# A change to a kernel

A Trainium2 kernel in raw Bass. Each change is traced through the code before it is run; then its result is given, and at the end why.

## The inputs

From the reference program:

~~~python
kernel_name = 'mk_xattn_seq_d2_seqx_r8_9d7c83'
~~~

The reference program's inputs, by name, type and shape:

~~~text
x: float32 [32, 64, 128]
ctx_768: float32 [32, 64, 96]
L0_xattn_Wq1: float32 [128, 1024]
L0_xattn_Wk1: float32 [128, 1024]
L0_xattn_Wv1: float32 [128, 1024]
L0_xattn_Wo1: float32 [1024, 128]
L0_xattn_bo1: float32 [128]
L0_xattn_Wq2: float32 [128, 1024]
L0_xattn_Wk2: float32 [96, 1024]
L0_xattn_Wv2: float32 [96, 1024]
L0_xattn_Wo2: float32 [1024, 128]
L0_xattn_bo2: float32 [128]
L0_xattn_Wp: float32 [128, 1024]
L0_xattn_bp: float32 [1024]
L0_xattn_Wf: float32 [512, 128]
L0_xattn_bf: float32 [128]
L0_xattn_g1: float32 [128]
L0_xattn_b1: float32 [128]
L0_xattn_g2: float32 [128]
L0_xattn_b2: float32 [128]
L0_xattn_g3: float32 [128]
L0_xattn_b3: float32 [128]
L1_xattn_Wq: float32 [128, 128]
L1_xattn_bq: float32 [128]
L1_xattn_Wk: float32 [96, 128]
L1_xattn_bk: float32 [128]
L1_xattn_Wv: float32 [96, 128]
L1_xattn_bv: float32 [128]
L1_xattn_Wo: float32 [128, 128]
L1_xattn_bo: float32 [128]
L1_xattn_ln_g: float32 [128]
L1_xattn_ln_b: float32 [128]
L1_xattn_W1: float32 [128, 512]
L1_xattn_b1: float32 [512]
L1_xattn_W2: float32 [512, 128]
L1_xattn_b2: float32 [128]
~~~

## The kernel

This version passes the check below. Parts that the changes do not touch are left out, as marked.

~~~python
import concourse.bass as bass
from concourse import mybir
from contextlib import ExitStack
F32 = mybir.dt.float32
F32R = mybir.dt.float32r
ACT = mybir.ActivationFunctionType
ALU = mybir.AluOpType
AX = mybir.AxisListType
B, N, D, C = 32, 64, 128, 96
H, DH = 16, 64
H1 = D // H
FF = 4 * D
EPS = 1e-5
ROWS = 128
TILES = B * N // ROWS
T = 2
GB = T * ROWS // N
GR = T * ROWS
GROUPS = TILES // T
PAIRS = H // 2
BANK = 512
SELF, CROSS, GEGLU, CROSS2, FFN = range(5)
# ... lines 23 to 27 left out
        return (7,) if g == 0 else (1, 7)
    return (1,)
def copiers(kind, p, g, i):
# ... lines 31 to 37 stand in the diff
        return 1, 0
    return 0, 1
class Step:
    def __init__(self, phase, first, turn=None, turns=1):
        self.phase, self.first, self.turn, self.turns = phase, first, turn, turns
        self.parity = first % 2
    def ahead(self, k):
        if self.first + k < GROUPS:
            return Step(self.phase, self.first + k, self.turn, self.turns)
        assert self.turn is None
        return Step(self.phase + 1, self.first + k - GROUPS) if self.phase + 1 < PHASES else None
    def before(self):
        if self.first > 0:
            return Step(self.phase, self.first - 1, self.turn, self.turns)
        return Step(SELF, GROUPS - 1) if self.phase == CROSS else None
    def is_group(self, phase, first):
        return self.turn is None and self.phase == phase and self.first == first
    def at(self, scale, offset=0):
        if self.turn is None:
            return self.first * scale + offset
        return self.turn * (2 * scale) + (self.first * scale + offset)
class Counts:
# ... lines 60 to 74 left out
    def use(self, kind, p, g, i=0):
        self.tick("full", (kind, p, g, i))
        for name, n in zip(("act", "dve"), copiers("up1" if kind == "up" and p == FFN else kind, p, g, i)):
            self.tick(name, (kind, p, g, i), n)
        if kind != "av":
            self.uses.append((kind, p, g, i))
    def vals(self, p, g, which):
        for i in which:
            self.use("val", p, g, i)
    def x(self, p, g):
# ... lines 85 to 91 stand in the diff
        self.tick("normed", (p, g))
        if p != CROSS2:
            self.tick("high", (p, g))
            if (p, g) != (SELF, 0):
                self.tick("rest", (p, g))
        if p in WITH_CTX:
            self.tick(f"ctx{g % 2}", (p, g), 16)
            self.tick("ctx_turned", (p, g))
        self.use("x", p, g)
    def p(self, p, g, which=None):
        if p == CROSS2:
            self.qk(p, g)
            self.use("v", p, g)
            return
        kind = "proj" if p in (SELF, CROSS) else "up"
        for i in which or range(8 if kind == "proj" else 4):
            self.use(kind, p, g, i)
            if kind == "up" and p == GEGLU:
                self.tick("gelu", (p, g, i))
# ... lines 111 to 113 left out
    def group(self, p, g):
        self.start[("act", p, g)] = self.total["act"]
        self.start[("dve", p, g)] = self.total["dve"]
        self.start[("uses", p, g)] = len(self.uses)
        one, two = Step(p, g).ahead(1), Step(p, g).ahead(2)
# ... lines 119 to 139 stand in the diff
            last = one.phase != CROSS2
            if g > 0:
                for i in (2, 3):
                    self.use("pt", p, g - 1, i)
# ... lines 144 to 160 left out
            if last:
                for i in (2, 3):
                    self.use("pt", p, g, i)
                self.p(one.phase, one.first, (0, 1))
                self.x(two.phase, two.first)
# ... lines 166 to 172 stand in the diff
                self.x(two.phase, two.first)
            if one and one.phase == p:
                self.p(one.phase, one.first, (2, 3))
            self.use("down", p, g)
# ... lines 177 to 195 left out
    def at(self, name, step, *rest, kind=None):
        head = (name,) if kind is None else (name, kind)
        tail = rest if kind is None else (rest or (0,))
        return self.linear(lambda g: self.value[(*head, step.phase, g, *tail)], step)
    def start_of(self, name, step):
        return self.linear(lambda g: self.start[(name, step.phase, g)], step)
    def bank(self, kind, step, i=0):
        return self.uses.index((kind, step.phase, step.first, i)) % 3
def attention_blocks(nc, w, out):
    cnt = Counts()
    ctx = ExitStack()
    with ctx:
# ... lines 208 to 213 left out
        rows = sb("rows", [ROWS, TILES * D])
        rows2 = sb("rows2", [ROWS, TILES * D])
# ... lines 216 to 226 left out
        wf = sb("wf", [128, FF // 128, D])
        w2 = sb("w2", [128, FF // 128, D])
# ... lines 229 to 249 left out
        pr = [sb(f"pr{t}", [ROWS, H * N]) for t in range(T)]
        mx = sb("mx", [ROWS, T, H])
        sm = sb("sm", [ROWS, T, H])
        rc = sb("rc", [ROWS, T, H])
        pt = [sb(f"pt{t}", [128, PAIRS, ROWS]) for t in range(T)]
        ge = [sb(f"ge{n}", [128, GR]) for n in range(2)]
        hid = [sb(f"hid{n}", [128, FF // 128, GR]) for n in range(2)]
# ... lines 257 to 278 left out
        scp = ps("scp", [128, 4, BANK])
        stage = [ps(f"stage{n}", [128, BANK]) for n in range(3)]
        out0p = ps("out0p", [128, BANK])
        full = sem("stage_full")
# ... lines 283 to 286 left out
        shifted = sem("shifted")
# ... lines 288 to 290 left out
        probs = sem("probs")
        probs_dve = sem("probs_dve")
# ... lines 293 to 301 left out
        biased = sem("biased")
        summed2 = sem("summed2")
# ... lines 304 to 312 left out
        out_turned = sem("out_turned")
        out_copied = sem("out_copied")
        high_o = sem("high_o")
        rest_o = sem("rest_o")
        added = sem("added")
# ... lines 318 to 339 left out
        def row_slice(buf, step, t=0, n=1):
            return buf[:, bass.ds(step.at(T * D, t * D), n * D)]
        def each_group(eng, body, looks_far=False):
            for p in range(PHASES):
                if p in (SELF, CROSS):
# ... lines 345 to 357 stand in the diff
            return kind == "down" or (kind == "up" and step.first >= 1) or \
                (kind == "x" and (step.first < 2 if step.phase == CROSS2 else step.first >= 2 and step.phase in (GEGLU, FFN)))
        def home(kind, step, i=0):
# ... lines 361 to 371 stand in the diff
            starts = s.turn is None and s.first == GROUPS - 1 and s.phase in (CROSS, CROSS2)
            three = s.ahead(3) if starts or s.phase in (GEGLU, FFN) else None
            return three if three and three.phase in (GEGLU, FFN) else None
# ... lines 375 to 378 left out
        def halves(ap):
            return ap.rearrange("p (h n) -> p h n", n=N)
# ... lines 381 to 400 left out
        def _(sp):
# ... lines 402 to 437 left out
            def load_ctx(step):
                sp.dma_start(ctx_in[step.parity][:, :, :],
                             c[:, bass.ds(step.at(T), T), :]).then_inc(ctx_loaded[step.parity], 16)
            for p in WITH_CTX:
                for g in range(2):
                    if p == CROSS2:
                        sp.wait_ge(ctx_turned, cnt.at("ctx_turned", Step(CROSS, GROUPS - 2 + g)))
                    load_ctx(Step(p, g))
                with sp.Fori(0, GROUPS // 2 - 1) as turn:
                    for g in range(2):
                        sp.wait_ge(ctx_turned, cnt.at("ctx_turned", Step(p, g, turn, GROUPS // 2 - 1)))
                        load_ctx(Step(p, g + 2, turn, GROUPS // 2 - 1))
            o = out.rearrange("b n d -> (b n) d").rearrange("(t p) d -> p t d", p=ROWS)
            def store(step):
                sp.wait_ge(dve, cnt.at("dve", step, kind="down"))
                sp.dma_start(o[:, bass.ds(step.at(T), T), :],
                             row_slice(rows2, step, 0, T).rearrange("p (t d) -> p t d", d=D)).then_inc(stored, 16)
# ... lines 455 to 459 left out
            sp.wait_ge(stored, 16 * GROUPS)
        @block.tensor
        def _(pe):
            def stage_for(group, kind, step, i=0):
# ... lines 464 to 474 stand in the diff
                        pe.wait_ge(dve, cnt.start_of("dve", group))
                    if into < 3:
                        return bank
                elif group is None and n < 3:
                    return bank
                kind, p, g, i = cnt.uses[n - 3]
                turn, turns = (group.turn, group.turns) if group is not None else (None, 1)
                a, v = copiers("up1" if kind == "up" and p == FFN else kind, p, g, i)
                if a:
                    pe.wait_ge(act, cnt.at("act", Step(p, g, turn, turns), i, kind=kind))
                if v:
                    pe.wait_ge(dve, cnt.at("dve", Step(p, g, turn, turns), i, kind=kind))
                return bank
            def keep_warm(bank, n):
                for _ in range(n):
                    nc.tensor.matmul(bank[:, 0:128], ident[:, :], ident[:, :], start=True, stop=True)
            def three(dst, weights, moving, start=True):
# ... lines 492 to 495 left out
            def x_step(s, group):
                bank = stage_for(group, "x", s)
                pe.wait_ge(normed, cnt.at("normed", s))
                if s.phase in WITH_CTX:
                    pe.wait_ge(ctx_loaded[s.parity], cnt.at(f"ctx{s.parity}", s))
                    for t in range(T):
                        last = nc.tensor.transpose(bank[0:C, GR + t * ROWS:GR + (t + 1) * ROWS],
                                                   ctx_in[s.parity][:, t, :], ident[:, :])
                    last.then_inc(ctx_turned, 1)
                for t in range(T):
                    last = nc.tensor.transpose(bank[:, t * ROWS:(t + 1) * ROWS], xn[:, t, :], ident[:, :])
                last.then_inc(full, 1)
# ... lines 508 to 525 left out
            def p_step(s, group, which=range(4)):
# ... lines 527 to 561 left out
            def scores_step(s, t, pairs=range(PAIRS)):
                before = s.before()
# ... lines 564 to 578 left out
            def cross2_scores_step(s, before):
                if before is None:
                    pe.wait_ge(act, cnt.at("act", Step(CROSS2, 1), kind="x"))
                    pe.wait_ge(dve, cnt.at("dve", Step(GEGLU, GROUPS - 2), kind="down"))
                else:
                    pe.wait_ge(shifted, cnt.at("shifted", before, 1))
# ... lines 585 to 593 left out
            def val_step(s, which, group=None):
                k = kdim[s.phase]
                if s.is_group(SELF, 0):
                    pe.wait_ge(rest_self, 5)
                if s.is_group(CROSS, 0):
                    pe.wait_ge(rest_cross, 3)
                for u in which:
                    t, i = divmod(u, 2)
                    bank = stage_for(group or s, "val", s, u)
                    last = three(bank[:, :], [m[0:k, t * ROWS:(t + 1) * ROWS] for m in keys_of(s)],
                                 [m[0:k, :].rearrange("p (m i d) -> p m i d", i=2, d=2 * DH)[:, :, i, :]
# ... lines 605 to 618 stand in the diff
                                                   pr[t][:, a * 128:(a + 1) * 128], ident[:, :])
                    last.then_inc(turned, 1)
            def cross2_turn_step(s, t):
                for c in range(2):
# ... lines 623 to 631 left out
                    last.then_inc(full, 1)
            def av_step(s, t):
# ... lines 634 to 649 left out
            def out_step(s, i):
                before = s.before()
# ... lines 652 to 667 left out
            def out_turn_step(s):
                pe.wait_ge(out_copied, cnt.at("out_copied", s))
                for t in range(T):
                    last = nc.tensor.transpose(out0p[:, GR + t * D:GR + (t + 1) * D], outT[:, t * ROWS:(t + 1) * ROWS],
                                               ident[:, :])
                last.then_inc(out0, 1)
            def cross2_out_step(s, t):
                if t == 0:
                    pe.wait_ge(dve, cnt.at("dve", s, kind="v"))
                    if s.is_group(CROSS2, 0):
                        pe.wait_ge(dve, cnt.at("dve", Step(GEGLU, GROUPS - 1), kind="down"))
# ... lines 679 to 688 left out
            def at_step(s, group):
# ... lines 690 to 693 left out
                last.then_inc(full, 1)
            def wo_step(s, group):
                bank = stage_for(group, "wo", s)
                pe.wait_ge(act, cnt.at("act", s, kind="at"))
                for t in range(T):
# ... lines 699 to 709 stand in the diff
                    before = s.before()
                    turn_step(s, 0)
                    if before:
                        out_turn_step(before)
                    x_step(two, s)
# ... lines 715 to 727 stand in the diff
                    out_step(s, 0)
# ... lines 729 to 734 stand in the diff
                        val_step(one, (3,), s)
                elif s.phase == CROSS2:
                    before, last = s.before(), one.phase != CROSS2
                    if before:
# ... lines 739 to 765 left out
                else:
                    if one:
                        p_step(one, s, (0, 1))
                    if two:
# ... lines 770 to 783 stand in the diff
            keep_warm(out0p, WARM_UP)
            x_step(Step(SELF, 0), None)
            keep_warm(out0p, WARM_UP // 2)
# ... lines 787 to 795 left out
        def _(sc):
            def copy(dst, s):
                return nc.scalar.activation(dst, s, ACT.Copy)
            def x_step(s):
                x_turned_step(s)
                if s.phase != CROSS2:
                    x_high_step(s)
            def x_turned_step(s):
                sc.wait_ge(full, cnt.at("full", s, kind="x"))
# ... lines 805 to 816 left out
            def x_high_step(s):
                sc.wait_ge(act, cnt.at("act", s, kind="x"))
                last = copy(src[s.parity][0][:, :], xT[s.parity][:, :])
                if s.phase == CROSS:
                    last = copy(ctx_src[s.parity][0][:, :], cT[s.parity][:, :])
                last.then_inc(high, 1)
            def p_step(s, which=range(4)):
                par = s.parity
                if s.phase in (SELF, CROSS):
                    for i in which:
                        if i in proj_by_dve(s.phase, s.first):
                            continue
                        sc.wait_ge(full, cnt.at("full", s, i, kind="proj"))
                        copy(*proj_copy(s, i)).then_inc(act, 1)
                elif s.phase == CROSS2:
                    sc.wait_ge(full, cnt.at("full", s, kind="qk"))
# ... lines 833 to 836 left out
                else:
                    for i in which:
                        sc.wait_ge(full, cnt.at("full", s, i, kind="up"))
                        bank = home("up", s, i)
# ... lines 841 to 846 stand in the diff
                            nc.scalar.activation(hid[par][:, i, :], bank[:, 0:GR], ACT.Gelu,
                                                 bias=cols[:, BF1 + i:BF1 + i + 1]).then_inc(act, 1)
            def exp_step(s, t):
                sc.wait_ge(shifted, cnt.at("shifted", s, t))
                nc.scalar.activation(pr[t][:, :], pr[t][:, :], ACT.Exp, scale=scale[s.phase]).then_inc(exped, 1)
            def load_table(function):
                nc.scalar.activation(seen_act[:, :], ident[:, 0:1], function)
            def pt_step(s, t):
                sc.wait_ge(turned, cnt.at("turned", s, t, 0))
                copy(pt[t][:, 0:4, :], scp[:, 2 * t, :].rearrange("p (q n) -> p q n", q=4)).then_inc(pt_act, 1)
            def cross2_pt_step(s, t):
                for c in range(2):
                    sc.wait_ge(full, cnt.at("full", s, 2 * t + c, kind="pt"))
                    copy(pt[t][:, 4 * c:4 * c + 4, :],
                         home("pt", s, 2 * t + c)[:, :].rearrange("p (q n) -> p q n", q=4)).then_inc(act, 1)
            def val_step(s, which):
                for u in which:
                    sc.wait_ge(full, cnt.at("full", s, u, kind="val"))
                    for b in range(copiers("val", s.phase, s.first, u)[0]):
                        copy(*value_copy(s, u, b)).then_inc(act, 1)
            def av_step(s, t):
                for i in range(2):
                    sc.wait_ge(full, cnt.at("full", s, 2 * t + i, kind="av"))
                    copy(*av_copy(s, 2 * t + i)).then_inc(act, 1)
            def out_step(s):
                sc.wait_ge(out_turned, cnt.at("out_turned", s))
                copy(outT[:, :], out0p[:, 0:GR]).then_inc(out_copied, 1)
            def high_out_step(p):
                sc.wait_ge(loaded_w[p]["o"], 16)
                copy(wo_s[p][0], raw[p]["o"]).then_inc(high_o, 1)
            def high_step(p, key, signal, n=1, which=None):
                to = {"q": wq_s, "k": wk_s, "v": wv_s}[key][p][0]
                sc.wait_ge(loaded_w[p][key], 16)
                w = H * DH // n
                for c in which or range(n):
                    copy(to[:, c * w:(c + 1) * w], raw[p][key][:, c * w:(c + 1) * w]).then_inc(signal, 1)
# ... lines 883 to 901 stand in the diff
                        if s.is_group(SELF, first):
                            high_step(CROSS, key, high_cross)
                    if s.is_group(SELF, 6):
                        high_out_step(CROSS)
                    if s.is_group(CROSS, 0):
                        sc.wait_ge(loaded_ffn, 16 * 8)
                        copy(wp_s[0][:, :], wp[:, :]).then_inc(high_w, 1)
                    if s.is_group(CROSS, 1):
                        copy(w1_s[0][:, :], w1[:, :]).then_inc(high_w, 1)
                    exp_step(one, 0)
                    out_step(s)
# ... lines 913 to 920 stand in the diff
                        p_step(two, range(2, 8))
                        val_step(one, (3,))
                elif s.phase == CROSS2:
                    before, last = s.before(), one.phase != CROSS2
# ... lines 925 to 973 left out
        def _(ve):
            def rest_step(key, c, n):
                of = {"q": wq_s, "k": wk_s, "v": wv_s}[key][SELF]
                at = slice(c * (H * DH // n), (c + 1) * (H * DH // n))
                nc.vector.tensor_tensor(of[1][:, at], raw[SELF][key][:, at], of[0].bitcast(F32)[:, at],
                                        ALU.subtract).then_inc(rest_self, 1)
            def stats_step(s):
# ... lines 981 to 992 left out
            def norm_step(s, turned=None):
# ... lines 994 to 1005 left out
            def p_step(s, which=range(4)):
# ... lines 1007 to 1038 left out
            def cross2_max_step(s, t):
                ve.wait_ge(scores, cnt.at("scores", s))
                nc.vector.tensor_reduce(mx[:, t, :].rearrange("p (r h) -> p r h", h=4), quarters(t), AX.X, ALU.max)\
                    .then_inc(maxed, 1)
            def cross2_shift_step(s, t, before):
                if t == 1 and before:
                    ve.wait_ge(full, cnt.at("full", before, 3, kind="pt"))
                ve.wait_ge(maxed, cnt.at("max", s, t))
                nc.vector.tensor_tensor(pr[t][:, :].rearrange("p (r h n) -> p r h n", r=4, n=N), quarters(t),
                                        mx[:, t, :].rearrange("p (r h) -> p r h", h=4)[:, :, :, None]
                                        .to_broadcast([ROWS, 4, 4, N]), ALU.subtract).then_inc(shifted, 1)
            def cross2_norm_step(s):
                ve.wait_ge(out0, cnt.at("out0", s))
# ... lines 1052 to 1054 left out
                ve.wait_ge(normr, cnt.at("norm", s))
                nc.vector.tensor_tensor(att[:, :, :].rearrange("p t (h v) -> p (t h) v", v=H1), o[:, :, 0:H1],
                                        r.to_broadcast([ROWS, T * H, H1]), ALU.mult).then_inc(atted, 1)
            def sum_step(s, t):
                ve.wait_ge(exped, cnt.at("exp", s, t))
                nc.vector.tensor_reduce(sm[:, t, :], halves(pr[t][:, :]), AX.X, ALU.add).then_inc(summed, 1)
                ve.wait_ge(summed, cnt.at("sums", s, t))
# ... lines 1062 to 1069 stand in the diff
                        continue
                    ve.wait_ge(full, cnt.at("full", s, u, kind="val"))
                    nc.vector.tensor_copy(*value_copy(s, u, 1)).then_inc(dve, 1)
            def av_step(s, t):
                for i in range(2):
                    ve.wait_ge(act, cnt.at("act", s, 2 * t + i, kind="av"))
                    of, bank = av_copy(s, 2 * t + i)
                    nc.vector.tensor_tensor(ot_r[:, :, i, t, :], bank, of.bitcast(F32), ALU.subtract).then_inc(dve, 1)
            def pt_step(s, t):
                ve.wait_ge(turned, cnt.at("turned", s, t, 1))
                nc.vector.tensor_copy(pt[t][:, 4:8, :],
                                      scp[:, 2 * t + 1, :].rearrange("p (q n) -> p q n", q=4)).then_inc(pt_dve, 1)
            def out_step(s):
                ve.wait_ge(out0, cnt.at("out0", s))
                r = row_slice(rows, s, 0, T)
                nc.vector.tensor_tensor(r, out0p[:, GR:GR + T * D], r, ALU.add).then_inc(added, 1)
            def wo_step(s):
                ve.wait_ge(full, cnt.at("full", s, kind="wo"))
                bank = home("wo", s)
# ... lines 1089 to 1099 stand in the diff
                    pt_step(s, 0)
                    if before:
                        out_step(before)
                    pt_step(s, 1)
# ... lines 1104 to 1114 stand in the diff
                    if two.phase != GEGLU:
                        val_step(one, (1,))
                    max_step(one, 1)
                    shift_step(one, 1)
                    if two.phase != GEGLU:
# ... lines 1120 to 1132 stand in the diff
                        stats_step(two)
                    cross2_max_step(s, 0)
                    cross2_shift_step(s, 0, before)
                    if before:
# ... lines 1137 to 1150 left out
                else:
                    if two and two.phase != s.phase:
                        norm_step(two)
                    if s.phase == GEGLU:
                        p_step(one, (0,))
                    if three:
                        stats_step(three)
                    if s.phase == GEGLU:
# ... lines 1159 to 1172 stand in the diff
            ve.wait_ge(high_self, 1)
            rest_step("q", 0, 2)
            ve.wait_ge(high, cnt.at("high", Step(SELF, 0)))
            hp, rp = src[0]
            nc.vector.tensor_tensor(rp[:, :], xT[0][:, :], hp.bitcast(F32)[:, :], ALU.subtract).then_inc(rest_first, 1)
            ve.wait_ge(high_self, 2)
            rest_step("q", 1, 2)
            ve.wait_ge(loaded_rows[1], 16)
            stats_step(Step(SELF, 1))
            for c in range(2):
                ve.wait_ge(high_self, 3 + c)
                rest_step("k", c, 2)
            ve.wait_ge(loaded_w[SELF]["v"], 16)
            nc.vector.tensor_copy(wv_s[SELF][0][:, :], raw[SELF]["v"]).then_inc(high_v, 1)
            ve.wait_ge(loaded_rows[2], 16)
            stats_step(Step(SELF, 2))
            p_step(Step(SELF, 0), (7,))
            ve.wait_ge(high_v, 1)
# ... lines 1191 to 1202 left out
        def _(gp):
# ... lines 1204 to 1208 left out
            def rstd_step(s):
                gp.wait_ge(epsed, cnt.at("rstd", s))
                nc.gpsimd.tensor_tensor(rstd[s.parity][:, :], veps[s.parity][:, :], neghalf[:, :], ALU.pow)\
                    .then_inc(rooted, 1)
            def bias_step(s):
# ... lines 1214 to 1229 left out
            def rest_step(s):
                if s.phase == CROSS2:
                    return
                gp.wait_ge(high, cnt.at("high", s))
                hp, rp = src[s.parity]
                last = nc.gpsimd.tensor_tensor(rp[:, :], xT[s.parity][:, :], hp.bitcast(F32)[:, :], ALU.subtract)
                if s.phase == CROSS:
                    hp, rp = ctx_src[s.parity]
                    last = nc.gpsimd.tensor_tensor(rp[:, :], cT[s.parity][:, :], hp.bitcast(F32)[:, :], ALU.subtract)
                last.then_inc(rest, 1)
            def norm_step(s, turned):
                if turned:
                    gp.wait_ge(full, cnt.at("full", turned, kind="x"))
                gp.wait_ge(rooted, cnt.at("rstd", s))
                nc.gpsimd.tensor_tensor(xn[:, :, :], row_slice(rows, s, 0, T).rearrange("p (t d) -> p t d", t=T),
                                        mv[s.parity][:, :, 0:1].to_broadcast([ROWS, T, D]), ALU.subtract)                    .then_inc(centred, 1)
                gp.wait_ge(centred, cnt.at("centred", s))
                nc.gpsimd.tensor_tensor(xn[:, :, :], xn[:, :, :], rstd[s.parity][:, :, None].to_broadcast([ROWS, T, D]),
                                        ALU.mult).then_inc(normed, 1)
# ... lines 1249 to 1252 left out
                                        ALU.subtract).then_inc(rest_cross, 1)
            def out_weight_step(p):
                nc.gpsimd.tensor_tensor(wo_s[p][1], raw[p]["o"], wo_s[p][0].bitcast(F32), ALU.subtract)\
# ... lines 1256 to 1263 stand in the diff
                nc.gpsimd.tensor_tensor(rest_part[:, :], whole[:, :], high_part.bitcast(F32)[:, :],
                                        ALU.subtract).then_inc(rest_w, 1)
            def mask_step(s):
                gp.wait_ge(act, cnt.at("act", s, kind="qk"))
                nc.gpsimd.tensor_tensor(
                    masked_keys(s),
                    kT[s.parity][:, :].rearrange("p (b n) -> p b n", b=GB)[:, :, None, :].to_broadcast([D, GB, 4, N]),
                    fourmask[:, None, :, None].to_broadcast([D, GB, 4, N]), ALU.mult).then_inc(masked, 1)
            def rows_step(s, turned):
                if s.turn is None and s.first == 2:
                    gp.wait_ge(dve, cnt.at("dve", Step(GEGLU, GROUPS - 1), kind="down"))
                gp.wait_ge(full, cnt.at("full", turned, kind="x"))
                nc.gpsimd.tensor_copy(xn[:, :, :], row_slice(rows, s, 0, T).rearrange("p (t d) -> p t d", t=T))\
                    .then_inc(normed, 1)
            def group(s):
                one, two = s.ahead(1), s.ahead(2)
# ... lines 1280 to 1291 stand in the diff
                            weight_step(key, n + 1)
                    if s.is_group(SELF, 6):
                        gp.wait_ge(high_o, 2)
                        out_weight_step(CROSS)
                    for n in range(2):
                        if s.is_group(CROSS, n):
                            ffn_weight_step(n)
                    if s.is_group(CROSS, 1):
# ... lines 1300 to 1308 stand in the diff
                    if one and one.phase == CROSS2:
                        mask_step(one)
                    if three:
# ... lines 1312 to 1326 left out
            nc.gpsimd.affine_select(out=headmask[:, :], in_=headmask[:, :], compare_op=ALU.is_ge, fill=0.0, base=0,
                                    pattern=[[-H1, H]], channel_multiplier=1).then_inc(made_mask, 1)
            gp.wait_ge(made_mask, 2)
            nc.gpsimd.affine_select(out=headmask[:, :], in_=headmask[:, :], compare_op=ALU.is_ge, fill=0.0, base=H1 - 1,
                                    pattern=[[H1, H]], channel_multiplier=-1).then_inc(made_mask, 1)
# ... lines 1332 to 1368 left out
~~~

## The check

Each version is built for the chip and then run in the instruction-level simulator with its race detector on. The run must end, and the outputs must be finite and agree with the reference within bounds. A version can fail by a data race, a semaphore race, a deadlock, NaN or inf, wrong values, a read of memory that it has not written, or a refusal by the build. The simulator fills memory that was never written with NaN and refuses most reads of bytes that still belong to an earlier tile.

## Change 1, to the kernel above

~~~diff
--- before.py
+++ after.py
@@ -31,7 +31,7 @@
     if kind == "proj":
         return (0, 1) if i in proj_by_dve(p, g) else (1, 0)
     if kind == "val":
-        return (2, 0) if i == 2 or (p, g, i) == (SELF, 0, 0) else (1, 1)
+        return (2, 0) if i == 2 or (p, g, i) == (SELF, 0, 0) or ((p, g) == (CROSS, GROUPS - 1) and i) else (1, 1)
     if kind == "av":
         return 1, 1
     if kind in ("x", "qk", "at", "up1", "pt"):
@@ -85,7 +85,7 @@
         if p != CROSS2:
             for name in ("stats", "mean", "rstd", "biased"):
                 self.tick(name, (p, g))
-            if (p in (SELF, CROSS) and (p, g) != (SELF, 0)) or (p == GEGLU and g < 2):
+            if (p in (SELF, CROSS) and (p, g) != (SELF, 0)) or (p == GEGLU and g < 3):
                 self.tick("centred", (p, g))
             if p == FFN:
                 self.tick("summed2", (p, g))
@@ -119,21 +119,29 @@
         if p in (SELF, CROSS):
             for t in range(T):
                 self.turned(p, g, t)
-            self.x(two.phase, two.first)
-            for i in range(4):
-                self.use("av", p, g, i)
-            if one.phase != GEGLU:
+            if one.phase == GEGLU:
+                for t in range(T):
+                    self.p(GEGLU, 0, (2 + t,))
+                    for i in range(2):
+                        self.use("av", p, g, 2 * t + i)
+                self.p(GEGLU, 1, (0, 1))
+                self.x(GEGLU, 2)
+                self.use("down", GEGLU, 0)
+                self.p(GEGLU, 1, (2, 3))
+            else:
+                self.x(two.phase, two.first)
+                for i in range(4):
+                    self.use("av", p, g, i)
                 self.vals(one.phase, one.first, range(3))
                 for t in range(T):
                     self.softmax(one.phase, one.first, t)
-            if one.phase == GEGLU:
-                self.p(one.phase, one.first, (2, 3))
-            elif two.phase == GEGLU:
-                self.vals(one.phase, one.first, (3,))
-                self.p(two.phase, two.first, (0, 1))
-            else:
-                self.p(two.phase, two.first)
-                self.vals(one.phase, one.first, (3,))
+                if two.phase == GEGLU:
+                    self.vals(one.phase, one.first, (3,))
+                    self.x(GEGLU, 1)
+                    self.p(GEGLU, 0, (0, 1))
+                else:
+                    self.p(two.phase, two.first)
+                    self.vals(one.phase, one.first, (3,))
             for name in ("out_turned", "out_copied", "out0", "added"):
                 self.tick(name, (p, g))
         elif p == CROSS2:
@@ -166,7 +174,7 @@
                 self.use("at", p, g)
                 self.p(one.phase, one.first, (2, 3))
                 self.use("wo", p, g)
-        else:
+        elif (p, g) != (GEGLU, 0):
             if one:
                 self.p(one.phase, one.first, (0, 1))
             if two:
@@ -345,13 +353,16 @@
                     for g in range(GROUPS):
                         body(Step(p, g))
                     continue
-                lead, tail = (2 if p == CROSS2 else 0), (4 if looks_far and p in (GEGLU, FFN) else 2)
+                lead, tail = (2 if p in (GEGLU, CROSS2) else 0), (4 if looks_far and p in (GEGLU, FFN) else 2)
+                if looks_far and p == GEGLU:
+                    lead = GROUPS - tail
                 for g in range(lead):
                     body(Step(p, g))
                 turns = (GROUPS - tail - lead) // 2
-                with eng.Fori(0, turns) as turn:
-                    body(Step(p, lead, turn, turns))
-                    body(Step(p, lead + 1, turn, turns))
+                if turns:
+                    with eng.Fori(0, turns) as turn:
+                        body(Step(p, lead, turn, turns))
+                        body(Step(p, lead + 1, turn, turns))
                 for g in range(GROUPS - tail, GROUPS):
                     body(Step(p, g))
         def own_bank(kind, step):
@@ -361,11 +372,16 @@
             if not own_bank(kind, step):
                 return stage[cnt.bank(kind, step, i)]
             if kind == "down":
+                if step.is_group(GEGLU, 0):
+                    return out0p[:, GR:2 * GR]
                 if step.is_group(GEGLU, GROUPS - 1):
                     return out0p
                 return scp[:, 2 + step.parity, :]
             if kind == "x":
                 return scp[:, 1, :]
+            if step.phase == GEGLU:
+                a, b, c = (stage[cnt.bank("up", Step(GEGLU, 0), n)] for n in (1, 2, 3))
+                return (a, b, scp[:, 0, :], c)[i]
             end = (cnt.start[("uses", step.phase, 0)] - 1) % 3
             return (stage[(end + 1) % 3], stage[(end + 2) % 3], out0p, stage[end])[i]
         def far(s):
@@ -464,11 +480,16 @@
                 n = cnt.uses.index((kind, step.phase, step.first, i))
                 bank = home(kind, step, i)
                 if own_bank(kind, step):
-                    if kind == "up" and i == 3:
+                    if kind == "up" and step.is_group(GEGLU, 1):
+                        if i == 2:
+                            pe.wait_ge(dve, cnt.at("dve", Step(CROSS, GROUPS - 1), 0, kind="av"))
+                        else:
+                            pe.wait_ge(dve, cnt.at("dve", Step(GEGLU, 0), min(i + 1, 3), kind="up"))
+                    elif kind == "up" and i == 3:
                         pe.wait_ge(dve, cnt.start_of("dve", group))
+                    if kind == "x" and step.is_group(GEGLU, 2):
+                        pe.wait_ge(dve, cnt.at("dve", Step(CROSS, GROUPS - 1), 1, kind="av"))
                     return bank
-                if kind == "up" and i == 2 and step.is_group(GEGLU, 1):
-                    pe.wait_ge(added, cnt.at("added", Step(CROSS, GROUPS - 1)))
                 if group is not None and (group.phase in (GEGLU, FFN) or group.is_group(CROSS2, 0)):
                     into = n - cnt.start[("uses", group.phase, group.first)]
                     if into == 2 and cnt.uses[n - 3][0] != "down":
@@ -605,14 +626,14 @@
                                   for m in wv_s[s.phase]])
                     last.then_inc(full, 1)
             def turn_step(s, t):
-                if s.is_group(CROSS, GROUPS - 1):
-                    pe.wait_ge(shifted, cnt.at("shifted", s, t))
-                    keep_warm(scp[:, 2 * t, :], 5)
-                if s.is_group(CROSS, GROUPS - 1) and t == 1:
-                    pe.wait_ge(probs_dve, 1)
-                else:
+                last_group = s.is_group(CROSS, GROUPS - 1)
+                if not last_group:
                     pe.wait_ge(probs, cnt.at("probs", s, t))
                 for c in range(2):
+                    if last_group and c == 0:
+                        pe.wait_ge(probs_dve, t + 1)
+                    elif last_group:
+                        pe.wait_ge(probs, cnt.at("probs", s, t))
                     for q in range(4):
                         a = 4 * c + q
                         last = nc.tensor.transpose(scp[:, 2 * t + c, q * 128:(q + 1) * 128],
@@ -699,11 +720,43 @@
                     last = nc.tensor.matmul(bank[:, t * D:(t + 1) * D], attT[:, t * ROWS:(t + 1) * ROWS],
                                             wo1[:, :], start=True, stop=True)
                 last.then_inc(full, 1)
+            def down_step(s):
+                bank = home("down", s)
+                wd = wf if s.phase == GEGLU else w2
+                for t in range(T):
+                    for i in range(FF // 128):
+                        last = nc.tensor.matmul(bank[:, t * D:(t + 1) * D],
+                                                hid[s.parity][:, i, t * ROWS:(t + 1) * ROWS], wd[:, i, :],
+                                                start=(i == 0), stop=(i == FF // 128 - 1))
+                last.then_inc(full, 1)
+            def last_cross_group(s):
+                first, second, third = s.ahead(1), s.ahead(2), s.ahead(3)
+                out_turn_step(s.before())
+                turn_step(s, 0)
+                p_step(first, s, (2,))
+                av_step(s, 0)
+                turn_step(s, 1)
+                p_step(first, s, (3,))
+                av_step(s, 1)
+                p_step(second, s, (0, 1))
+                out_step(s, 0)
+                out_step(s, 1)
+                x_step(third, s)
+                pe.wait_ge(dve, cnt.at("dve", first, 3, kind="up"))
+                down_step(first)
+                p_step(second, s, (2, 3))
+                pe.wait_ge(dve, cnt.at("dve", first, kind="down"))
+                out_turn_step(s)
             def group(s):
                 one, two = s.ahead(1), s.ahead(2)
+                if s.is_group(CROSS, GROUPS - 1):
+                    last_cross_group(s)
+                    return
+                if s.is_group(GEGLU, 0):
+                    return
                 if s.phase in (GEGLU, FFN) or s.is_group(CROSS2, 0):
                     pe.wait_ge(act, cnt.start_of("act", s))
-                    pe.wait_ge(dve, cnt.start_of("dve", s) - 1)
+                    pe.wait_ge(dve, cnt.start_of("dve", s) - (0 if s.is_group(GEGLU, 1) else 1))
                 if s.phase in (SELF, CROSS):
                     if s.is_group(CROSS, 0):
                         pe.wait_ge(loaded_ffn, 16 * 8)
@@ -715,13 +768,6 @@
                     turn_step(s, 1)
                     av_step(s, 0)
                     av_step(s, 1)
-                    if one.phase == GEGLU:
-                        p_step(one, s, (2, 3))
-                        out_step(s, 0)
-                        out_step(s, 1)
-                        out_turn_step(s)
-                        pe.wait_ge(dve, cnt.at("dve", one, 3, kind="up"))
-                        return
                     val_step(one, range(3), s)
                     scores_step(one, 0)
                     scores_step(one, 1)
@@ -729,6 +775,7 @@
                     out_step(s, 1)
                     if two.phase == GEGLU:
                         val_step(one, (3,), s)
+                        x_step(s.ahead(3), s)
                         p_step(two, s, (0, 1))
                     else:
                         proj_step(two, s)
@@ -770,14 +817,7 @@
                         x_step(two, s)
                     if one and one.phase == s.phase:
                         p_step(one, s, (2, 3))
-                    bank = home("down", s)
-                    wd = wf if s.phase == GEGLU else w2
-                    for t in range(T):
-                        for i in range(FF // 128):
-                            last = nc.tensor.matmul(bank[:, t * D:(t + 1) * D],
-                                                    hid[s.parity][:, i, t * ROWS:(t + 1) * ROWS], wd[:, i, :],
-                                                    start=(i == 0), stop=(i == FF // 128 - 1))
-                    last.then_inc(full, 1)
+                    down_step(s)
                     if one and one.phase == CROSS2:
                         cross2_scores_step(one, None)
             pe.wait_ge(made_ident, 2)
@@ -841,6 +881,8 @@
                         if s.phase == GEGLU:
                             if i >= 2:
                                 sc.wait_ge(dve, cnt.at("dve", s, i - 2, kind="up"))
+                            elif s.is_group(GEGLU, 1):
+                                sc.wait_ge(dve, cnt.at("dve", Step(GEGLU, 0), i + 2, kind="up"))
                             nc.scalar.activation(ge[i % 2][:, :], bank[:, GR:2 * GR], ACT.Gelu,
                                                  bias=cols[:, BP + 4 + i:BP + 5 + i]).then_inc(gelued, 1)
                         else:
@@ -883,19 +925,36 @@
             def at_step(s):
                 sc.wait_ge(full, cnt.at("full", s, kind="at"))
                 copy(attT[:, :], home("at", s)[:, 0:GR]).then_inc(act, 1)
+            def last_cross_group(s):
+                first, second, third = s.ahead(1), s.ahead(2), s.ahead(3)
+                x_turned_step(second)
+                pt_step(s, 0)
+                load_table(ACT.Gelu)
+                p_step(first, (0, 1))
+                x_high_step(second)
+                pt_step(s, 1)
+                p_step(first, (2,))
+                av_step(s, 0)
+                p_step(first, (3,))
+                av_step(s, 1)
+                p_step(second, (0, 1))
+                out_step(s)
+                x_turned_step(third)
+                x_high_step(third)
+                p_step(second, (2, 3))
             def group(s):
                 one, two = s.ahead(1), s.ahead(2)
+                if s.is_group(CROSS, GROUPS - 1):
+                    last_cross_group(s)
+                    return
+                if s.is_group(GEGLU, 0):
+                    return
                 if s.phase in (SELF, CROSS):
                     pt_step(s, 0)
                     x_turned_step(two)
                     pt_step(s, 1)
                     av_step(s, 0)
                     av_step(s, 1)
-                    if one.phase == GEGLU:
-                        x_high_step(two)
-                        p_step(one, (2, 3))
-                        out_step(s)
-                        return
                     val_step(one, range(3))
                     x_high_step(two)
                     for key, first in (("q", 3), ("k", 4), ("v", 5)):
@@ -913,8 +972,6 @@
                     if two.phase == GEGLU:
                         val_step(one, (3,))
                         exp_step(one, 1)
-                        load_table(ACT.Gelu)
-                        p_step(two, (0, 1))
                     else:
                         p_step(two, range(2))
                         exp_step(one, 1)
@@ -1062,8 +1119,9 @@
                 nc.vector.reciprocal(rc[:, t, :], sm[:, t, :]).then_inc(recip, 1)
             def probs_step(s, t):
                 ve.wait_ge(recip, cnt.at("recip", s, t))
-                nc.vector.tensor_tensor(halves(pr[t][:, :]), halves(pr[t][:, :]),
-                                        rc[:, t, :, None].to_broadcast([ROWS, H, N]), ALU.mult).then_inc(probs_dve, 1)
+                p = halves(pr[t][:, 0:H // 2 * N])
+                nc.vector.tensor_tensor(p, p, rc[:, t, 0:H // 2, None].to_broadcast([ROWS, H // 2, N]), ALU.mult)\
+                    .then_inc(probs_dve, 1)
             def val_step(s, which):
                 for u in which:
                     if not copiers("val", s.phase, s.first, u)[1]:
@@ -1089,11 +1147,42 @@
                 nc.vector.tensor_tensor(row_slice(rows2, s, 0, T).rearrange("p (t d) -> p t d", t=T),
                                         bank[:, 0:GR].rearrange("p (t d) -> p t d", t=T),
                                         bias[:, None, BO3, :].to_broadcast([ROWS, T, D]), ALU.add).then_inc(dve, 1)
+            def down_step(s):
+                ve.wait_ge(full, cnt.at("full", s, kind="down"))
+                if s.phase == GEGLU:
+                    ve.wait_ge(biased, cnt.at("biased", s))
+                else:
+                    ve.wait_ge(summed2, cnt.at("summed2", s))
+                bank = home("down", s)
+                r = row_slice(rows if s.phase == GEGLU else rows2, s, 0, T)
+                nc.vector.tensor_tensor(r, bank[:, 0:GR], r, ALU.add).then_inc(dve, 1)
+            def last_cross_group(s):
+                first, second, third, fourth = (s.ahead(n) for n in range(1, 5))
+                pt_step(s, 0)
+                probs_step(s, 1)
+                out_step(s.before())
+                p_step(first, (0, 1))
+                pt_step(s, 1)
+                p_step(first, (2,))
+                av_step(s, 0)
+                p_step(first, (3,))
+                av_step(s, 1)
+                p_step(second, (0, 1))
+                stats_step(fourth)
+                down_step(first)
+                p_step(second, (2, 3))
+                norm_step(fourth, third)
+                out_step(s)
             def group(s):
                 one, two = s.ahead(1), s.ahead(2)
                 three = far(s)
+                if s.is_group(CROSS, GROUPS - 1):
+                    last_cross_group(s)
+                    return
+                if s.is_group(GEGLU, 0):
+                    return
                 if s.phase in (SELF, CROSS):
-                    three = s.ahead(3)
+                    three = s.ahead(4 if two.phase == GEGLU else 3)
                     if s.is_group(CROSS, 0):
                         ve.wait_ge(loaded_small, 16 * len(VECTORS))
                     before = s.before()
@@ -1104,11 +1193,6 @@
                     stats_step(three)
                     av_step(s, 0)
                     av_step(s, 1)
-                    if one.phase == GEGLU:
-                        p_step(one, (2, 3))
-                        out_step(s)
-                        norm_step(three, two)
-                        return
                     val_step(one, (0,))
                     max_step(one, 0)
                     shift_step(one, 0)
@@ -1120,13 +1204,12 @@
                         p_step(two, (1,))
                     sum_step(one, 0)
                     if two.phase == GEGLU:
-                        val_step(one, (1,))
+                        probs_step(one, 0)
                     sum_step(one, 1)
-                    if two.phase == GEGLU:
-                        probs_step(one, 1)
-                    val_step(one, (3,))
-                    if two.phase == GEGLU:
-                        p_step(two, (0, 1))
+                    if two.phase != GEGLU:
+                        val_step(one, (3,))
+                    if three.is_group(GEGLU, 0):
+                        stats_step(s.ahead(4))
                 elif s.phase == CROSS2:
                     before, last = s.before(), one.phase != CROSS2
                     if two.phase == FFN:
@@ -1159,14 +1242,7 @@
                         p_step(one, (1, 2, 3))
                     if three:
                         norm_step(three, two)
-                    ve.wait_ge(full, cnt.at("full", s, kind="down"))
-                    if s.phase == GEGLU:
-                        ve.wait_ge(biased, cnt.at("biased", s))
-                    else:
-                        ve.wait_ge(summed2, cnt.at("summed2", s))
-                    bank = home("down", s)
-                    r = row_slice(rows if s.phase == GEGLU else rows2, s, 0, T)
-                    nc.vector.tensor_tensor(r, bank[:, 0:GR], r, ALU.add).then_inc(dve, 1)
+                    down_step(s)
             ve.wait_ge(loaded_rows[0], 16)
             stats_step(Step(SELF, 0))
             norm_step(Step(SELF, 0))
@@ -1256,8 +1332,10 @@
                     .then_inc(rest_o, 1)
             def probs_step(s, t):
                 gp.wait_ge(recip, cnt.at("recip", s, t))
-                nc.gpsimd.tensor_tensor(halves(pr[t][:, :]), halves(pr[t][:, :]),
-                                        rc[:, t, :, None].to_broadcast([ROWS, H, N]), ALU.mult).then_inc(probs, 1)
+                h = H // 2 if s.is_group(CROSS, GROUPS - 1) else 0
+                p = halves(pr[t][:, h * N:])
+                nc.gpsimd.tensor_tensor(p, p, rc[:, t, h:, None].to_broadcast([ROWS, H - h, N]), ALU.mult)\
+                    .then_inc(probs, 1)
             def ffn_weight_step(n):
                 whole, (high_part, rest_part) = ((wp, wp_s), (w1, w1_s))[n]
                 gp.wait_ge(high_w, n + 1)
@@ -1280,12 +1358,15 @@
                 three = far(s)
                 if s.phase == CROSS2 and two.phase == FFN:
                     rstd_step(two)
-                if s.phase in (SELF, CROSS):
+                if s.is_group(CROSS, GROUPS - 1):
+                    rest_step(two)
+                    rstd_step(three)
+                    norm_step(three, two)
+                elif s.phase in (SELF, CROSS):
                     three = s.ahead(3)
                     rstd_step(three)
-                    if one.phase != GEGLU:
-                        norm_step(three, two)
-                        bias_step(three)
+                    norm_step(three, two)
+                    bias_step(three)
                     rest_step(two)
                     for n, (key, first) in enumerate((("q", 3), ("k", 4), ("v", 5))):
                         if s.is_group(SELF, first):
@@ -1300,9 +1381,8 @@
                         gp.wait_ge(loaded_ffn, 16 * 8)
                         nc.gpsimd.tensor_copy(wv1_by_parity[:, :, :, :],
                                               wv1[:, :].rearrange("p (a e d) -> p e a d", e=2, d=H1)).then_inc(made_wv, 1)
-                    if one.phase != GEGLU:
-                        for t in range(1 if two.phase == GEGLU else T):
-                            probs_step(one, t)
+                    for t in range(T):
+                        probs_step(one, t)
                 else:
                     if s.phase == CROSS2 and two.phase == CROSS2:
                         rows_step(two, one)
~~~

### Trace

1. Hunks, in order.
 - `copiers`: values 1 to 3 of (CROSS,7) become (2,0).
 - `x`: `centred` ticks for GEGLU 0 to 2.
 - `group` counts: new order around CROSS,6 and CROSS,7; GEGLU,0 is empty.
 - `each_group`: GEGLU lead 2; far-looking engines unroll all 8 groups.
 - `home`: down(GEGLU,0) goes to `out0p[:, GR:2*GR]`; GEGLU ups go to three stage banks plus `scp` bank 0.
 - `stage_for`: new waits for up(GEGLU,1) and x(GEGLU,2).
 - `turn_step`, PE, ACT and DVE `last_cross_group`, and `ge` waits.
 - Probabilities of CROSS,7 split between DVE (columns 0-511 of `pr[t]`) and GpSimd (columns 512-1023).
 - `stats_step` runs further ahead; GpSimd normalises GEGLU,2.

2. Sizes: TILES = 16, T = 2, GROUPS = 8, GR = 256. CROSS,7 counts uses as up(0,2), av0, av1, up(0,3), av2, av3, up(1,0), up(1,1), x(2), down(0), up(1,2), up(1,3). PE `last_cross_group` raises `full` in that order. DVE increments `dve` as up(0,0), up(0,1) (counted in CROSS,6), up(0,2), av0, av1, up(0,3), av2, av3, up(1,0), up(1,1), down(0), up(1,2), up(1,3). ACT increments `act` as x(1), av0 to av3, x(2), and `high` as 0, 1, 2. All agree with the counts.

3. Value copies. ACT loops `range(copiers(...)[0])`, so it copies both halves for u = 1, 2, 3. DVE copies only u = 0 and no longer calls value 1 or 3 in CROSS,6. Totals agree.

4. Stage rotation. Let val3 of CROSS,7 use bank b. Then x(1) = b+1, up(0,0) = b+2, up(0,1) = b, up(0,2) = b+1, up(0,3) = b+2. The n-3 rule makes up(0,1) wait for val3, up(0,2) for ACT's x(1) copy, up(0,3) for DVE's up(0,0). up(1,0) in b waits for up(0,1), up(1,1) in b+1 waits for up(0,2), and up(1,3) in b+2 waits via `min(i + 1, 3)` for up(0,3). Each wait names the previous occupant.

5. `scp`. up(1,2) in bank 0 waits for DVE av0, and x(2) in bank 1 for DVE av1. The av bank lines are left out; on the DVE queue these increments also follow `pt_step(s, 0)`. DVE av itself waits for the ACT av copy. down(1) uses bank 3 after GEGLU,1's start wait, which covers av3.

6. Group start after the move. Does PE need `down` or `up` last? The last `dve` tick before GEGLU,1 is up(1,3), and the wait is `start_of - 0`, so stage banks and `ge` are free. From GEGLU,2 the last tick is a down again and -1 leaves only that one. The loop covers groups 2 to 5, two turns, with ahead(2) reaching 7; the irregular groups 0 and 1 are outside. Far-looking engines have lead 4, tail 4, turns 0, guarded by `if turns:`.

7. `ge[i % 2]`. For GEGLU,1, i = 0 and 1, ACT waits for DVE up(0,2) and up(0,3). For i = 2, 3 it waits for up(1,0), up(1,1). `hid[0]` is reused by GEGLU,2 only after DVE has seen down(0) full. Closed.

8. Probabilities. DVE writes `pr[t][:, 0:512]`, GpSimd `pr[t][:, 512:]`, both after `recip`. `turn_step` c = 0 reads columns 0-511 after `probs_dve >= t + 1`, and c = 1 reads the rest after `probs`. Only CROSS,7 increments `probs_dve`, t = 0 then t = 1. The softmax tick lines are left out; GpSimd now increments for both t in every group, the regular pattern.

9. Statistics ahead by one, with `mv`, `veps`, `rstd` on two parities. stats(GEGLU,1) at the end of CROSS,5 reuses slot 1 of CROSS,7. DVE has by then done `p_step(two, (1,))`, whose projection followed x(CROSS,7) and so `normed`. stats(GEGLU,2) in CROSS,6 follows `pt_step(s, 1)`, whose turn PE issued after x(GEGLU,0). stats(GEGLU,3) follows up(1,1), hence norm(1). stats(GEGLU,4) follows DVE `norm_step(fourth, third)`, which follows x(2) if its left-out body honours `turned`. Order 0, 1, 2, 3, 4 matches the ticks.

10. `xn`. GpSimd norm(1) waits for full x(0), and norm(2) waits for full x(1). `centred` has exactly these GEGLU increments 0, 1, 2. Bias of GEGLU,2 was not in GpSimd's CROSS,7 branch before either; the lines that could do it, in the GEGLU branch, are left out, and GpSimd still executes GEGLU,0.

11. `xT` and `src`. x_turned(1) rewrites `xT[1]` after ACT saw val3 of CROSS,7; x_high(1) comes later still. x_turned(2) and x_high(2) rewrite parity 0 after ACT saw full up(0,3), so PE's reads of `src[0]` are finished.

12. Deadlock walk. PE turn 0 needs `probs_dve` 1 and GpSimd's half, both issued in CROSS,6. up(0,2) needs ACT's first step. DVE `pt_step(s, 0)` gets turn 0, then probs(1), then up(0,0) and up(0,1) after ACT's gelus. ACT pt1 needs turn 1, which follows av0 on PE and needs both halves of pt(0). ACT gelu(1,1) needs up(0,3), which DVE has done before av1. DVE norm(3) needs rstd(3), left for GpSimd's GEGLU,0 branch, whose stats input is already issued. PE's last out turn needs `dve` of down(0), and DVE `out_step(s)` stands after it. No cycle in the printed lines.

13. `out0p`. PE writes columns 0-255 in out_step, then down(0) writes 256-511 after `dve` of up(0,3), which also follows DVE's out_step(CROSS,6). Then `pe.wait_ge(dve, ... kind="down")` and `out_copied` protect the final out turn. In bytes, no overlap is unordered. Is the bank ordered? ACT's `copy(outT[:, :], out0p[:, 0:GR])` waits for `out_turned`; down waits for neither `out_copied` nor anything ACT does after that copy. The Trainium skill's PSUM page says a TensorE write and a ScalarE read of one bank and quadrant at the same time collide, even in disjoint columns. Between them stand PE's x(2) transposes and the `normed` wait, which give distance but no order.

14. Does that gap decide the check? The printed `val_step` lets ACT and DVE read one bank unordered, so bank sharing of reads is not refused, if the left-out `value_copy` gives both engines the same quadrants. The case here is write against read of different bytes, dangerous on the chip. In the simulator it fails if it is judged by happens-before per bank, or if the two meet in time. ACT's copy follows two short gelus and needs out_step only; PE has two transposes first.

15. Accumulation bits: down's start clears bits in the `out0p` bank only after out_step's sums are complete, and t = 1 starts after t = 0 has ended. By the skill's PSUM page only bits are cleared, so the data of columns 0-255 stay.

16. Weighing: counts, slots, waits and bytes close. The riskiest new access is down(0) in `out0p[:, GR:2*GR]`; its bytes are closed by the `dve` up(0,3) wait and by the wait on down before the last out turn. The bank-level neighbour with ACT's copy is the only open fault and is only possible. A pass is somewhat more likely, with a bank race as the alternative.

Verdict before the run: it passes the check (chance of passing: 60 in 100).

### Result

The version failed with a data race.

~~~text
PsumBankConflict: PSUM bank conflict (core 0): Activation READ(out0p) and the earlier PE WRITE(out0p) both use PSUM bank 7, partitions 0-31, and nothing orders them: the earlier instruction is PE instruction #3789 and engine Activation is only synchronized with PE instructions through #3779.
Prior Instruction I-4606 :  PE Matmult out=[dt.float32@out0p_set+384:[[512, 128], [1, 128]]] in=[dt.float32@wf_set+384:[[512, 128], [1, 128]], dt.float32@hid0_set+896:[[1024, 128], [1, 128]]] start_tensor_calc=False stop_tensor_calc=True tile_size=(128, 128) tile_position=(0, 0)  update:S[stage_full]++1
Current Instruction I-6476 : ACT Activation wait:S[out_turned]>=16 out=[dt.float32@attT_set:[[256, 128], [1, 256]]] in=[dt.float32@out0p_set:[[512, 128], [1, 256]], 0, 1, 0] func=ActivationFunctionType.Copy  update:S[out_copied]++1
~~~

## Trying a fix

Step 13 found it: PE #3789 is the last `down_step(first)` matmul (`out0p_set+384`), Activation's READ is `copy(outT[:, :], out0p[:, 0:GR])`, and #3779 fits the last `out_step` matmul. Down must wait for `out_copied`, which the later `out_turn_step(s)` awaits too late.

~~~diff
--- before.py
+++ after.py
@@ -744,4 +744,5 @@
                 x_step(third, s)
                 pe.wait_ge(dve, cnt.at("dve", first, 3, kind="up"))
+                pe.wait_ge(out_copied, cnt.at("out_copied", s))
                 down_step(first)
                 p_step(second, s, (2, 3))
~~~

The wait puts ACT's read of `out0p` before every matmul of down(0), and so also before DVE's read of that bank. No cycle arises: ACT reaches `out_step(s)` after up(1,0) and up(1,1), which PE issued earlier, and needs nothing of down(0). No count changes. The remaining risk is a later fault that the first one hid, in GpSimd's left-out GEGLU branch or in the moved statistics. Chance of passing: 77 in 100.

The patched version passed the check.

The run confirms that PE's wait for `out_copied` before `down_step(first)` removes the reported conflict and exposes no second fault in the check; the patched version was not run on a chip. It cures the fault. By the printed `home`, leaving down(GEGLU,0) in `scp[:, 2 + step.parity, :]` is another place to mend; which waits that bank would then need rests on the left-out lines that place the av outputs.

## Why change 1 failed

The Trainium skill's PSUM page gives the rule: a TensorE write and a ScalarE read of one bank and quadrant must be ordered, disjoint columns included. Before the change, down(GEGLU,0) had its home in `scp`, and `out_turn_step(s)`, behind `out_copied`, preceded it on PE. On a chip, overlapping accesses are not arbitrated: they raise `PSUM_COLLISION`, and the colliding read mostly returns wrong data.

The trace in hindsight. Step 13 found the exact pair and correctly said that no wait orders it. Step 14 then talked it down: "so bank sharing of reads is not refused". Distance through "two transposes first" is no order either. Step 16 called the fault "only possible" and rated a pass likelier. The printed waits sufficed to decide: `sc.wait_ge(out_turned, ...)` against `pe.wait_ge(dve, cnt.at("dve", first, 3, kind="up"))`, with `out_turned` raised before both the down and the copy. The line that raises `out_turned` is left out; that it belongs to `out_step` is read from the counts and from #3779 in the message.

No step visited a second pair on that bank: DVE's new `down_step` reads `out0p[:, GR:2*GR]` after `full`, unordered with ACT's copy in the failing version. By the skill page two such reads can also collide on the chip. The two unordered reads that step 14 found in `val_step` are no such pair: `value_copy`, left out above, gives ACT partitions 0-63 and DVE partitions 64-127 of the bank, different quadrants. The patched version orders this pair too, since DVE's read follows down(0), which now follows the copy.

To carry over. When a change moves a matmul output into the free half of a PSUM bank, list every other engine that still reads or writes the other half in the same quadrants and require that waits, direct or through other engines, order the matmul against each such access, because disjoint columns and intervening instructions give no order.
